# A change to a kernel

A Trainium2 kernel in raw Bass. Each change is traced through the code before it is run; then its result is given, and at the end why.

## The inputs

From the reference program:

~~~python
kernel_name = 'mk_seq_postln_d1_jaxref_r8_452bc5'
~~~

The reference program's inputs, by name, type and shape:

~~~text
L0_attn_x: float32 [4, 1024, 128]
L0_attn_delta: float32 [128, 2, 1]
L0_attn_alpha: float32 [128, 2, 1]
L0_attn_beta: float32 [128, 2, 1]
L0_attn_gamma: float32 [128, 2]
L0_attn_omega: float32 [128]
L0_ffn_router_w: float32 [8, 128]
L0_ffn_router_b: float32 [8]
L0_ffn_w1: float32 [8, 512, 128]
L0_ffn_b1: float32 [8, 512]
L0_ffn_w2: float32 [8, 128, 512]
L0_ffn_b2: float32 [8, 128]
L0_ffn_ln_w: float32 [128]
L0_ffn_ln_b: float32 [128]
~~~

## The kernel

This version passes the check below.

~~~python
import math
from contextlib import ExitStack
import concourse.bass as bass
from concourse import mybir
f32 = mybir.dt.float32
f32r = mybir.dt.float32r
bf16 = mybir.dt.bfloat16
i32 = mybir.dt.int32
ALU = mybir.AluOpType
ACT = mybir.ActivationFunctionType
AX = mybir.AxisListType
P = 128
BATCH, SEQ, D = 4, 1024, 128
T = BATCH * SEQ
E, FF, TOP = 8, 512, 2
FC = FF // P
CH = 2 * P
NCH = T // CH
NT = T // P
CB = SEQ // CH
SCALE = math.sqrt(0.5)
LN_EPS, FFN_EPS = 1e-5, 1e-12
BIG = 3.0e38
GROUPS = [4, 8, 14, 6]
G = len(GROUPS)
T0 = [sum(GROUPS[:g]) for g in range(G + 1)]
SLOTS = [TOP * m + E - 1 for m in GROUPS]
N0 = [sum(SLOTS[:g]) for g in range(G + 1)]
NS = N0[G]
PAIRS = NS // 2
assert T0[G] == NT and NS % 2 == 0 and all(m % 2 == 0 for m in GROUPS)
SCHEDULE = [
    ("A", 0, 2), ("R", 0), ("A", 2, 2),
    ("AC", 0, 2, 4), ("RC", 1, 2), ("AC", 4, 7, 6), ("RC", 2, 11), ("AC", 13, 3, 13), ("RC", 3, 16),
    ("C", 18, 6), ("DC", 24, 6, 0), ("C", 30, 9), ("DC", 39, 7, 6),
    ("D", 13),
]
POOL = [("a", 0), ("w", 0), ("w", 1), ("a", 1), ("w", 2), ("w", 3), ("S", 0, 0, 4), ("a", 2), ("S", 0, 4, 4), ("a", 3), ("a", 4), ("a", 5)]
POOL += [("S", 1, 0, 4), ("a", 6), ("S", 1, 4, 6), ("a", 7), ("S", 1, 10, 6)] + [("a", a) for a in range(8, 13)]
POOL += [("S", 2, 0, 6), ("a", 13), ("S", 2, 6, 6), ("a", 14), ("S", 2, 12, 6), ("a", 15), ("S", 2, 18, 10)]
POOL += [("g", 0), ("g", 1), ("S", 3, 0, 12), ("n", 0), ("n", 1), ("g", 2), ("p", 0), ("n", 2)]
for _d in range(3, 6):
    POOL += [("g", _d), ("p", _d - 2), ("n", _d)]
POOL += [("p", 4), ("p", 5), ("g", 6), ("g", 7), ("n", 6), ("n", 7)]
for _d in range(6, 11):
    POOL += [("p", _d), ("g", _d + 2), ("n", _d + 2)]
POOL += [("p", 11), ("p", 12), ("g", 13), ("n", 13), ("g", 14), ("n", 14), ("p", 13), ("g", 15), ("n", 15)]
POOL += [("p", 14), ("p", 15), ("p", 16)]
PREP_DVE = 12
CONST = 11
def at_least(eng, sem, value):
    if not (isinstance(value, int) and value <= 0):
        eng.wait_ge(sem, value)
def repeat(eng, lo, hi, body):
    if hi - lo <= 1:
        for i in range(lo, hi):
            body(i)
    else:
        with eng.Fori(lo, hi) as i:
            body(i)
def segment(eng, n, body, last_apart=False, first=1):
    for i in range(first):
        body(i)
    hi = n - 1 if last_apart and n > 1 else n
    repeat(eng, first, hi, body)
    if hi < n:
        body(n - 1)
def ema_moe_kernel(nc, xT, prm, rows, rwT, w1T, w2T, b1, b2, out):
    xs_dram = nc.dram_tensor("slots_in", [NS * P, D], f32).ap()
    y_dram = nc.dram_tensor("slots_out", [NS * P, D], f32).ap()
    bias_dram = nc.dram_tensor("bias_parts", [3, E * FF + E * D], bf16).ap()
    ctx = ExitStack()
    with ctx:
        def sb(name, shape, dt=f32):
            return ctx.enter_context(nc.sbuf_tensor(name, shape, dt))
        def sem(name):
            return ctx.enter_context(nc.semaphore(name))
        x_sb = sb("x_sb", [P, T])
        x2 = sb("x2", [P, NT, D])
        w1h, w1l = sb("w1h", [P, E * FF], f32r), sb("w1l", [P, E * FF], f32r)
        w2 = sb("w2", [P, E * FF])
        yg = sb("yg", [P, NCH, 2 * TOP, D])
        stage = yg[:, :, :, :].rearrange("p a b c -> p (a b c)")
        bias = sb("bias", [P, 2, E, FF], bf16)
        b1_rows, b2_rows = (bias[:, k].rearrange("p e f -> p (e f)") for k in range(2))
        bcol = sb("bcol", [P, 40])
        bpart = sb("bpart", [P, 3, 40], bf16)
        prm_sb = sb("prm_sb", [P, 9])
        row_sb = sb("row_sb", [P, E + 2 * D])
        rb, lnw, lnb = row_sb[:, 0:E], row_sb[:, E:E + D], row_sb[:, E + D:E + 2 * D]
        rw_sb, rwc = sb("rw_sb", [P, E]), sb("rwc", [P, E])
        zeros = sb("zeros", [P, 8 * D])
        ident, centre = sb("ident", [P, P]), sb("centre", [P, P])
        ones, before = sb("ones", [P, P], bf16), sb("before", [P, P], bf16)
        power = sb("power", [P, 4])
        pa, q, cf, om = sb("pa", [P, 4]), sb("q", [P, 2]), sb("cf", [P, 2]), sb("om", [P, 1])
        keep = sb("keep", [P, NCH + 1])
        carry = sb("carry", [P, 2])
        h = sb("h", [P, 2, CH])
        t1, t2, v, th, p, s = (sb(n, [P, CH]) for n in ("t1", "t2", "v", "th", "p", "s"))
        st_a, mv_a, ve_a, rs_a = sb("st_a", [P, 2, 6]), sb("mv_a", [P, 2, 2]), sb("ve_a", [P, 2]), sb("rs_a", [P, 2])
        M = max(GROUPS)
        logit = sb("logit", [P, NT, E])
        oh = [sb("oh1", [P, M, E]), sb("oh2", [P, M, E])]
        ra, rk = sb("ra", [P, M, E]), sb("rk", [P, M, E])
        rm = [sb("rm1", [P, M]), sb("rm2", [P, M])]
        rkm, rd, rth = sb("rkm", [P, M]), sb("rd", [P, M]), sb("rth", [P, M])
        both = sb("both", [P, M, E], bf16)
        tot, inc = sb("tot", [P, E, M]), sb("inc", [P, E, M])
        nti, ends, base = sb("nti", [P, E]), sb("ends", [P, E]), sb("base", [P, E])
        fill = sb("fill", [P, E, M])
        spos = sb("spos", [P, M, E])
        slotf = sb("slotf", [P, TOP, M])
        slots = sb("slots", [P, TOP, NT], i32)
        wts = sb("wts", [P, TOP, NT])
        rev = sb("rev", [P, E])
        k128 = sb("k128", [P, M])
        restart = {m: sb(f"restart{m}", [P, E * m]) for m in sorted(set(GROUPS))}
        JM = max(SLOTS)
        jidx, ecmp, esum = sb("jidx", [1, JM]), sb("ecmp", [1, JM, E]), sb("esum", [1, JM])
        eid = sb("eid", [1, PAIRS + 1, 4], i32)
        xs = sb("xs", [P, 2, D])
        xh, xl = sb("xh", [P, 2 * P], f32r), sb("xl", [P, 2 * P], f32r)
        g = [sb(f"g{k}", [P, FF]) for k in range(2)]
        gt = [sb(f"gt{k}", [P, FF]) for k in range(2)]
        y_sb = sb("y_sb", [P, 2, D])
        z, zn, u = sb("z", [P, 2, D]), sb("zn", [P, 2, D]), sb("u", [P, 2, D])
        xb = sb("xb", [P, 2, D])
        o_sb = sb("o_sb", [P, 2, D])
        st_d, mv_d, ve_d, rs_d = sb("st_d", [P, 4, 6]), sb("mv_d", [P, 4, 2]), sb("ve_d", [P, 4]), sb("rs_d", [P, 4])
        def pb(name):
            return ctx.enter_context(nc.psum_tensor(name, [P, 512], f32))
        bank_a, bank_x = pb("bank_a"), pb("bank_x")
        bank_z = [pb(f"bank_z{k}") for k in range(2)]
        bank_g = [pb(f"bank_g{k}") for k in range(2)]
        bank_y = [pb(f"bank_y{k}") for k in range(2)]
        pace = sb("pace", [P, 1])
        stok = bank_a[:, 0:CH]
        raw = bank_a[:, CH:CH + 2 * E]
        prm_in, row_in, rw_in, b_in = sem("prm_in"), sem("row_in"), sem("rw_in"), sem("b_in")
        x_in = [sem(f"x_in{k}") for k in range(4)]
        w_in = [sem(f"w_in{k}") for k in range(4)]
        bias_out, bias_back = sem("bias_out"), sem("bias_back")
        cleared = [sem(f"cleared{k}") for k in range(G)]
        const = sem("const")
        pa_tanh = sem("pa_tanh")
        prep = sem("prep")
        rwc_ps = sem("rwc_ps")
        whigh, wlow = sem("whigh"), sem("wlow")
        h1_ready, h2_ready, carry_ready = sem("h1_ready"), sem("h2_ready"), sem("carry_ready")
        t1_ready, t2_ready, v_ready, th_ready = sem("t1_ready"), sem("t2_ready"), sem("v_ready"), sem("th_ready")
        p_ready, s_ready, stok_ready = sem("p_ready"), sem("s_ready"), sem("stok_ready")
        st_ready, mv_ready, ve_ready, rs_ready = sem("st_ready"), sem("mv_ready"), sem("ve_ready"), sem("rs_ready")
        x2_ready = sem("x2_ready")
        route = sem("route")
        both_ready, counted, rd_ready, rth_ready = sem("both_ready"), sem("counted"), sem("rd_ready"), sem("rth_ready")
        slots_ready, experts_ready = sem("slots_ready"), sem("experts_ready")
        scattered = [sem(f"scattered{k}") for k in range(G)]
        xs_in, xsT_ready, xh_ready, xl_ready = sem("xs_in"), sem("xsT_ready"), sem("xh_ready"), sem("xl_ready")
        z_ready, g_ready, gT_ready = sem("z_ready"), sem("g_ready"), sem("gT_ready")
        gt_ready, y_ready, y_moved = sem("gt_ready"), sem("y_ready"), sem("y_moved")
        y_out = sem("y_out")
        gathering = [sem(f"gathering{k}") for k in range(2)]
        gathered = sem("gathered")
        za_ready, z_done, dst_ready = sem("za_ready"), sem("z_done"), sem("dst_ready")
        dmv_ready, dvar_ready, drs_ready = sem("dmv_ready"), sem("dvar_ready"), sem("drs_ready")
        zn_ready, xb_ready, u_ready = sem("zn_ready"), sem("xb_ready"), sem("u_ready")
        o_ready, o_out = sem("o_ready"), sem("o_out")
        block = ctx.enter_context(nc.Block())
        @block.sync
        def _(sp):
            sp.dma_start(prm_sb[:], prm).then_inc(prm_in, 16)
            XP = T // 4
            sp.dma_start(x_sb[:, 0:XP], xT[:, 0:XP]).then_inc(x_in[0], 16)
            sp.dma_start(rw_sb[:], rwT).then_inc(rw_in, 16)
            sp.dma_start(row_sb[:], rows.to_broadcast([P, E + 2 * D])).then_inc(row_in, 16)
            sp.dma_start(bcol[:, 0:32], b1).then_inc(b_in, 16)
            sp.dma_start(bcol[:, 32:40], b2).then_inc(b_in, 16)
            def clear(gr):
                for n in range(N0[gr], N0[gr + 1], 8):
                    k = min(8, N0[gr + 1] - n)
                    sp.dma_start(xs_dram[n * P:(n + k) * P, :].rearrange("(p r) d -> p (r d)", p=P),
                                 zeros[:, 0:k * D]).then_inc(cleared[gr], 16)
            sp.wait_ge(const, 1)
            clear(0)
            for k in range(2):
                cols = slice(k * 2048, (k + 1) * 2048)
                sp.dma_start(stage[:, cols], w1T[:, cols]).then_inc(w_in[k], 16)
            sp.dma_start(x_sb[:, XP:2 * XP], xT[:, XP:2 * XP]).then_inc(x_in[1], 16)
            sp.wait_ge(prep, PREP_DVE)
            for r in range(3):
                sp.dma_start(bias_dram[r, 0:E * FF].rearrange("(p c) -> p c", p=P),
                             bpart[:, r, 0:32]).then_inc(bias_out, 16)
                sp.dma_start(bias_dram[r, E * FF:].rearrange("(p c) -> p c", p=P),
                             bpart[:, r, 32:40]).then_inc(bias_out, 16)
            for k in range(2):
                cols = slice(k * 2048, (k + 1) * 2048)
                sp.dma_start(w2[:, cols], w2T[:, cols]).then_inc(w_in[2 + k], 16)
            sp.wait_ge(bias_out, 6 * 16)
            sp.wait_ge(const, CONST)
            sp.dma_start(b1_rows[0:3, :], bias_dram[:, 0:E * FF]).then_inc(bias_back, 16)
            sp.dma_start(bias[0:3, 1, :, 0:D], bias_dram[:, E * FF:].rearrange("r (e d) -> r e d", e=E))\
                .then_inc(bias_back, 16)
            for k in range(2, 4):
                sp.dma_start(x_sb[:, k * XP:(k + 1) * XP], xT[:, k * XP:(k + 1) * XP]).then_inc(x_in[k], 16)
            for gr in range(1, G):
                clear(gr)
            def load(b):
                at_least(sp, xsT_ready, b)
                sp.dma_start(xs[:], xs_dram[bass.ds(b * 2 * P, 2 * P), :].rearrange("(k p) d -> p k d", p=P))\
                    .then_inc(xs_in, 16)
            def store_y(b):
                sp.wait_ge(y_moved, 2 * b + 2)
                sp.dma_start(y_dram[bass.ds(b * 2 * P, 2 * P), :].rearrange("(k p) d -> p k d", p=P), y_sb[:])\
                    .then_inc(y_out, 16)
            def store_o(d):
                sp.wait_ge(o_ready, d + 1)
                sp.dma_start(out[bass.ds(d * CH, CH), :].rearrange("(k p) d -> p k d", p=P), o_sb[:])\
                    .then_inc(o_out, 16)
            def group_wait(b):
                for k in range(G):
                    if N0[k] // 2 == b:
                        sp.wait_ge(scattered[k], 16 * TOP * GROUPS[k])
            first_of = [N0[k] // 2 for k in range(G)]
            def pairs(b0, n, d0=None):
                at = b0
                while at < b0 + n:
                    if at + 2 in first_of and at + 2 < PAIRS:
                        group_wait(at + 2)
                    end = at + 1
                    while end < b0 + n and end + 2 not in first_of and (end + 2 < PAIRS) == (at + 2 < PAIRS) \
                            and at >= 1 and (d0 != 0 or at >= b0 + 2):
                        end += 1
                    def body(b, at=at):
                        if at + 2 < PAIRS:
                            load(b + 2)
                        if at >= 1:
                            store_y(b - 1)
                        if d0 is not None and not (d0 == 0 and at < b0 + 2):
                            store_o(b - b0 + d0 - 2)
                    repeat(sp, at, end, body)
                    at = end
            group_wait(0)
            load(0)
            load(1)
            for seg in SCHEDULE:
                if seg[0] in ("C", "AC"):
                    pairs(seg[1], seg[2])
                elif seg[0] == "RC":
                    pairs(seg[2], 2)
                elif seg[0] == "DC":
                    _, b0, n, d0 = seg
                    pairs(b0, n, d0)
                    if b0 + n == PAIRS:
                        store_y(PAIRS - 1)
                elif seg[0] == "D":
                    repeat(sp, seg[1] - 2, NCH, store_o)
            sp.wait_ge(o_out, 16 * NCH)
        @block.gpsimd
        def _(pool):
            pool.memset(zeros[:], 0.0).then_inc(const, 1)
            pool.memset(ident[:], 0.0).then_inc(const, 1)
            pool.memset(ones[:], 1.0).then_inc(const, 1)
            pool.wait_ge(const, 3)
            pool.affine_select(out=ident[:], in_=ident[:], compare_op=ALU.not_equal, fill=1.0, base=0,
                               pattern=[[-1, P]], channel_multiplier=1).then_inc(const, 1)
            pool.affine_select(out=before[:], in_=ones[:], compare_op=ALU.is_gt, fill=0.0, base=0,
                               pattern=[[1, P]], channel_multiplier=-1).then_inc(const, 1)
            pool.memset(power[:], -0.5).then_inc(const, 1)
            imprecise = dict(channel_multiplier=0, allow_small_or_imprecise_dtypes=True)
            pool.iota(rev[:], pattern=[[-1, E]], base=E, **imprecise).then_inc(const, 1)
            pool.iota(k128[:], pattern=[[P, M]], base=0, **imprecise).then_inc(const, 1)
            pool.iota(jidx[:], pattern=[[1, JM]], base=0, **imprecise).then_inc(const, 1)
            pool.memset(b1_rows, 0.0).then_inc(const, 1)
            pool.memset(bias[:, 1, :, 0:D], 0.0).then_inc(const, 1)
            def scatter(gr, k0, n):
                if k0 == 0:
                    pool.wait_ge(slots_ready, gr + 1)
                    pool.wait_ge(cleared[gr], 16 * -(-SLOTS[gr] // 8))
                for k in range(k0, k0 + n):
                    t, top = T0[gr] + k // TOP, k % TOP
                    pool.indirect_dma_start(
                        out=xs_dram, out_offset=bass.IndirectOffsetOnAxis(ap=slots[:, top, t:t + 1], axis=0),
                        in_=x2[:, t, :], in_offset=None, bounds_check=NS * P - 1, oob_is_err=False,
                    ).then_inc(scattered[gr], 16)
            def gather(d):
                written = next(N0[gr + 1] * P for gr in range(G) if 2 * d < T0[gr + 1])
                for gr in range(G):
                    if 2 * d == T0[gr]:
                        pool.wait_ge(y_out, 16 * ((N0[gr + 1] - 1) // 2 + 1))
                if d >= 2:
                    pool.wait_ge(gathering[d % 2], 64 * (d // 2))
                for k in range(2):
                    for top in range(TOP):
                        pool.indirect_dma_start(
                            out=yg[:, d, 2 * k + top, :], out_offset=None, in_=y_dram[0:written, :],
                            in_offset=bass.IndirectOffsetOnAxis(ap=slots[:, top, 2 * d + k:2 * d + k + 1], axis=0),
                            bounds_check=written - 1, oob_is_err=False,
                        ).then_inc(gathering[d % 2], 16)
            def split_low(k):
                cols = slice(k * 1024, (k + 1) * 1024)
                pool.wait_ge(whigh, k // 2 + 1)
                pool.tensor_tensor(w1l[:, cols], stage[:, cols], w1h[:, cols].bitcast(f32), ALU.subtract)\
                    .then_inc(wlow, 1)
            for item in POOL:
                kind, d = item[0], item[1]
                if kind == "w":
                    split_low(d)
                    continue
                if kind == "a":
                    pool.wait_ge(ve_ready, d + 1)
                    pool.tensor_tensor(rs_a[:], ve_a[:], power[:, 0:2], ALU.pow).then_inc(rs_ready, 1)
                elif kind == "S":
                    scatter(*item[1:])
                elif kind == "g":
                    gather(d)
                elif kind == "n":
                    pool.wait_ge(gathering[d % 2], 64 * (d // 2 + 1))
                    pool.engine_nop().then_inc(gathered, 1)
                else:
                    pool.wait_ge(dvar_ready, d + 1)
                    pool.tensor_tensor(rs_d[:], ve_d[:], power[:], ALU.pow).then_inc(drs_ready, 1)
        @block.scalar
        def _(act):
            act.wait_ge(prm_in, 16)
            act.activation(pa[:], prm_sb[:, 0:4], ACT.Tanh, scale=0.5).then_inc(pa_tanh, 1)
            def split_high():
                for k in range(2):
                    cols = slice(k * 2048, (k + 1) * 2048)
                    act.wait_ge(w_in[k], 16)
                    act.activation(w1h[:, cols], stage[:, cols], ACT.Copy).then_inc(whigh, 1)
            def scale_h1(a):
                act.wait_ge(h1_ready, a + 1)
                if isinstance(a, int) and a == 0:
                    act.wait_ge(prep, 6)
                else:
                    act.wait_ge(t2_ready, a)
                act.activation(t1[:], h[:, 0, :], ACT.Copy, scale=cf[:, 0:1]).then_inc(t1_ready, 1)
            def tanh_v(a):
                act.wait_ge(v_ready, a + 1)
                at_least(act, p_ready, a)
                act.activation(th[:], v[:], ACT.Tanh).then_inc(th_ready, 1)
            def high_x(b):
                act.wait_ge(xsT_ready, b + 1)
                act.activation(xh[:], bank_x[:, 0:2 * P], ACT.Copy).then_inc(xh_ready, 1)
            def gelu(n, k):
                act.wait_ge(z_ready, n + 1)
                act.activation(g[k][:], bank_z[k][:], ACT.Gelu).then_inc(g_ready, 1)
            def move_g(n, k):
                act.wait_ge(gT_ready, n + 1)
                act.activation(gt[k][:], bank_g[k][:], ACT.Copy).then_inc(gt_ready, 1)
            def move_y(n, k, first=False):
                act.wait_ge(y_ready, n + 1)
                if k == 0 and not first:
                    act.wait_ge(y_out, 8 * n)
                act.activation(y_sb[:, k, :], bank_y[k][:, 0:D], ACT.Copy).then_inc(y_moved, 1)
            def pair(b, a=None):
                first, last = isinstance(b, int) and b == 0, isinstance(b, int) and b == PAIRS - 1
                if isinstance(a, int) and a == NCH:
                    a = None
                gelu(2 * b, 0)
                if not first:
                    move_g(2 * b - 1, 1)
                if a is not None:
                    scale_h1(a)
                if not last:
                    high_x(b + 1)
                gelu(2 * b + 1, 1)
                move_g(2 * b, 0)
                if a is not None:
                    tanh_v(a)
                if not first:
                    move_y(2 * b - 2, 0, first=isinstance(b, int) and b == 1)
                    move_y(2 * b - 1, 1)
            groups_routed = 0
            for seg in SCHEDULE:
                kind = seg[0]
                if kind == "A":
                    if seg[1] == 0:
                        scale_h1(0)
                        tanh_v(0)
                    repeat(act, seg[1] + 1, seg[1] + seg[2] + 1, lambda a: (scale_h1(a), tanh_v(a)))
                elif kind in ("R", "RC"):
                    gr = seg[1]
                    if kind == "RC":
                        pair(seg[2])
                        pair(seg[2] + 1)
                    if gr == 0:
                        split_high()
                    act.wait_ge(rd_ready, gr + 1)
                    act.activation(rth[:, 0:GROUPS[gr]], rd[:, 0:GROUPS[gr]], ACT.Tanh, scale=0.5)\
                        .then_inc(rth_ready, 1)
                elif kind == "AC":
                    _, b0, n, a0 = seg
                    if b0 == 0:
                        high_x(0)
                    segment(act, n, lambda i, b0=b0, a0=a0: pair(b0 + i, a0 + i + 1), a0 + n == NCH,
                            first=2 if b0 == 0 else 1)
                elif kind == "C":
                    segment(act, seg[2], lambda i, b0=seg[1]: pair(b0 + i), seg[1] + seg[2] == PAIRS)
                elif kind == "DC":
                    _, b0, n, d0 = seg
                    segment(act, n, lambda i, b0=b0: pair(b0 + i), b0 + n == PAIRS)
                    if b0 + n == PAIRS:
                        move_g(NS - 1, 1)
                        move_y(NS - 2, 0)
                        move_y(NS - 1, 1)
        @block.tensor
        def _(pe):
            pe.wait_ge(prep, 7)
            pe.wait_ge(rw_in, 16)
            pe.matmul(bank_a[:, 0:E], centre[:], rw_sb[:], start=True, stop=True).then_inc(rwc_ps, 1)
            pe.wait_ge(prep, 8)
            def turn_s(a):
                pe.wait_ge(s_ready, a + 1)
                at_least(pe, x2_ready, a)
                for k in range(2):
                    pe.transpose(stok[:, k * P:(k + 1) * P], s[:, k * P:(k + 1) * P], ident[:])
                for k in range(2):
                    last = pe.matmul(raw[:, k * E:(k + 1) * E], s[:, k * P:(k + 1) * P], rwc[:], start=True, stop=True)
                last.then_inc(stok_ready, 1)
            def turn_x(b):
                pe.wait_ge(xs_in, 16 * (b + 1))
                at_least(pe, xl_ready, b)
                for k in range(2):
                    last = pe.transpose(bank_x[:, k * P:(k + 1) * P], xs[:, k, :], ident[:])
                last.then_inc(xsT_ready, 1)
            def experts(b):
                _, values = nc.values_load_multi_w_load_instructions(
                    eid[0:1, bass.ds(b, 1), :], engines=[mybir.EngineType.PE], min_val=0, max_val=(E - 1) * FF,
                    skip_runtime_bounds_check_because="counts of experts, kept to E - 1 by a minimum on the chip")
                return values
            def up(b, k, e):
                cols = bass.ds(e, FF)
                if k == 0:
                    pe.wait_ge(xl_ready, b + 1)
                at_least(pe, g_ready, 2 * b + k - 1)
                xhk, xlk = xh[:, k * P:(k + 1) * P], xl[:, k * P:(k + 1) * P]
                zb = bank_z[k][:]
                pe.matmul(zb, xhk, w1h[:, cols], start=True, stop=False)
                pe.matmul(zb, xhk, w1l[:, cols], start=False, stop=False)
                pe.matmul(zb, xlk, w1h[:, cols], start=False, stop=False)
                pe.matmul(zb, ones[:], b1_rows[:, cols], start=False, stop=True).then_inc(z_ready, 1)
            def turn_g(n, k):
                pe.wait_ge(g_ready, n + 1)
                at_least(pe, gt_ready, n - 1)
                for c in range(FC):
                    last = pe.transpose(bank_g[k][:, c * P:(c + 1) * P], g[k][:, c * P:(c + 1) * P], ident[:])
                last.then_inc(gT_ready, 1)
            def down(n, k, e):
                pe.wait_ge(gt_ready, n + 1)
                at_least(pe, y_moved, n - 1)
                yb = bank_y[k][:, 0:D]
                for c in range(FC):
                    pe.matmul(yb, gt[k][:, c * P:(c + 1) * P], w2[:, bass.ds(e + c * P, P)],
                              start=(c == 0), stop=False)
                pe.matmul(yb, ones[:], b2_rows[:, bass.ds(e, D)], start=False, stop=True)\
                    .then_inc(y_ready, 1)
            def pair(b, a=None):
                first, last = isinstance(b, int) and b == 0, isinstance(b, int) and b == PAIRS - 1
                before0, before1, own0, own1 = experts(b)
                up(b, 0, own0)
                if not first:
                    turn_g(2 * b - 1, 1)
                    down(2 * b - 2, 0, before0)
                up(b, 1, own1)
                if not last:
                    turn_x(b + 1)
                turn_g(2 * b, 0)
                if not first:
                    down(2 * b - 1, 1, before1)
                if a is not None:
                    turn_s(a)
            for seg in SCHEDULE:
                kind = seg[0]
                if kind == "A":
                    segment(pe, seg[2], lambda i, a0=seg[1]: turn_s(a0 + i))
                elif kind in ("R", "RC"):
                    gr = seg[1]
                    m = GROUPS[gr]
                    if kind == "RC":
                        pair(seg[2])
                    pe.wait_ge(both_ready, gr + 1)
                    pe.wait_ge(x2_ready, T0[gr + 1] // 2)
                    mm = both[:].rearrange("p t e -> p (t e)")[:, 0:m * E]
                    pe.matmul(bank_a[:, 0:m * E], before[:], mm, start=True, stop=True)
                    pe.matmul(bank_a[:, P:P + m * E], ones[:], mm, start=True, stop=True).then_inc(counted, 1)
                    if kind == "RC":
                        pair(seg[2] + 1)
                    pe.wait_ge(experts_ready, gr + 1)
                elif kind == "AC":
                    _, b0, n, a0 = seg
                    if b0 == 0:
                        turn_x(0)
                        pe.wait_ge(wlow, 4)
                        for k in range(2, 4):
                            pe.wait_ge(w_in[k], 16)
                        pe.wait_ge(bias_back, 32)
                    segment(pe, n, lambda i, b0=b0, a0=a0: pair(b0 + i, a0 + i), first=2 if b0 == 0 else 1)
                elif kind == "C":
                    segment(pe, seg[2], lambda i, b0=seg[1]: pair(b0 + i), seg[1] + seg[2] == PAIRS)
                elif kind == "DC":
                    _, b0, n, d0 = seg
                    segment(pe, n, lambda i, b0=b0: pair(b0 + i), b0 + n == PAIRS)
                    if b0 + n == PAIRS:
                        turn_g(NS - 1, 1)
                        before0, before1, _, _ = experts(PAIRS)
                        down(NS - 2, 0, before0)
                        down(NS - 1, 1, before1)
        @block.vector
        def _(dve):
            steps = [0]
            def prepared(ins):
                ins.then_inc(prep, 1)
                steps[0] += 1
            dve.memset(carry[:], 0.0).then_inc(carry_ready, 1)
            dve.memset(keep[:], 1.0).then_inc(route, 1)
            dve.memset(ve_d[:], 1.0).then_inc(route, 1)
            dve.memset(eid[:], 0).then_inc(route, 1)
            for m in restart:
                dve.memset(restart[m][:], 1.0).then_inc(route, 1)
            ROUTE0 = 3 + len(restart)
            dve.wait_ge(route, ROUTE0)
            dve.memset(keep[:, 0:NCH + 1:CB], 0.0).then_inc(route, 1)
            for m in restart:
                dve.memset(restart[m][:, 0:E * m:m], 0.0).then_inc(route, 1)
            ROUTE0 += 1 + len(restart)
            rc = [ROUTE0]
            def link(ins):
                rc[0] += 1
                ins.then_inc(route, 1)
                dve.wait_ge(route, rc[0])
            dve.wait_ge(pa_tanh, 1)
            prepared(dve.tensor_scalar(pa[:], pa[:], 0.5, 0.5, ALU.mult, ALU.add))
            dve.wait_ge(prep, 1)
            prepared(dve.tensor_tensor(q[:], pa[:, 0:2], pa[:, 2:4], ALU.mult))
            prepared(dve.tensor_tensor(cf[:], pa[:, 0:2], prm_sb[:, 4:6], ALU.mult))
            dve.wait_ge(prep, 3)
            prepared(dve.tensor_scalar(q[:], q[:], -1.0, 1.0, ALU.mult, ALU.add))
            prepared(dve.tensor_scalar(om[:], prm_sb[:, 8:9], 0.5, None, ALU.mult))
            prepared(dve.scalar_tensor_tensor(cf[:], cf[:], 0.5 * SCALE, prm_sb[:, 6:8], ALU.mult, ALU.mult))
            dve.wait_ge(const, 9)
            prepared(dve.tensor_scalar(centre[:], ident[:], -1.0 / D, None, ALU.add))
            dve.wait_ge(rwc_ps, 1)
            prepared(dve.tensor_copy(rwc[:], bank_a[:, 0:E]))
            dve.wait_ge(b_in, 32)
            prepared(dve.tensor_copy(bpart[:, 0, :], bcol[:]))
            dve.wait_ge(prep, 9)
            prepared(dve.tensor_tensor(bcol[:], bcol[:], bpart[:, 0, :], ALU.subtract))
            dve.wait_ge(prep, 10)
            prepared(dve.tensor_copy(bpart[:, 1, :], bcol[:]))
            dve.wait_ge(prep, 11)
            prepared(dve.tensor_tensor(bpart[:, 2, :], bcol[:], bpart[:, 1, :], ALU.subtract))
            dve.wait_ge(prep, PREP_DVE)
            assert steps[0] == PREP_DVE
            def mix_1(a):
                xc = x_sb[:, bass.ds(a * CH, CH)]
                dve.wait_ge(carry_ready, a + 1)
                for n, ready in ((0, h1_ready), (1, h2_ready)):
                    dve.tensor_tensor_scan(h[:, n, :], q[:, n:n + 1].to_broadcast([P, CH]), xc,
                                           carry[:, n:n + 1], ALU.mult, ALU.add).then_inc(ready, 1)
                dve.wait_ge(h2_ready, a + 1)
                dve.tensor_tensor(carry[:], h[:, :, CH - 1], keep[:, bass.ds(a + 1, 1)].to_broadcast([P, 2]),
                                  ALU.mult).then_inc(carry_ready, 1)
            def mix_v(a):
                xc = x_sb[:, bass.ds(a * CH, CH)]
                dve.wait_ge(t1_ready, a + 1)
                dve.scalar_tensor_tensor(t2[:], h[:, 1, :], cf[:, 1:2], t1[:], ALU.mult, ALU.add)\
                    .then_inc(t2_ready, 1)
                dve.wait_ge(t2_ready, a + 1)
                dve.scalar_tensor_tensor(v[:], xc, om[:, 0:1], t2[:], ALU.mult, ALU.add).then_inc(v_ready, 1)
            def mix_2(a):
                xc = x_sb[:, bass.ds(a * CH, CH)]
                dve.wait_ge(th_ready, a + 1)
                dve.scalar_tensor_tensor(p[:], th[:], 1.0, v[:], ALU.add, ALU.mult).then_inc(p_ready, 1)
                dve.wait_ge(p_ready, a + 1)
                dve.tensor_tensor(s[:], p[:], xc, ALU.add).then_inc(s_ready, 1)
            def mix_3(a):
                dve.wait_ge(stok_ready, a + 1)
                for k in range(2):
                    last = dve.bn_stats(st_a[:, k, :], stok[:, k * P:(k + 1) * P])
                last.then_inc(st_ready, 1)
                dve.wait_ge(st_ready, a + 1)
                dve.memset(pace[:], 0.0)
                for k in range(2):
                    last = dve.bn_aggr(mv_a[:, k, :], st_a[:, k, :])
                last.then_inc(mv_ready, 1)
                dve.wait_ge(mv_ready, a + 1)
                dve.tensor_scalar(ve_a[:], mv_a[:, :, 1], LN_EPS, None, ALU.add).then_inc(ve_ready, 1)
            def mix_4(a):
                dve.wait_ge(rs_ready, a + 1)
                for k in range(2):
                    dve.tensor_scalar(logit[:, bass.ds(2 * a + k, 1), :].rearrange("p a e -> p (a e)"),
                                      raw[:, k * E:(k + 1) * E], rs_a[:, k:k + 1], None, ALU.mult)
                for k in range(2):
                    last = dve.tensor_scalar(x2[:, bass.ds(2 * a + k, 1), :].rearrange("p a e -> p (a e)"),
                                             stok[:, k * P:(k + 1) * P], mv_a[:, k, 0:1], rs_a[:, k:k + 1],
                                             ALU.subtract, ALU.mult)
                last.then_inc(x2_ready, 1)
            def route_group(gr, beside=None):
                m, t0 = GROUPS[gr], T0[gr]
                full = [P, m, E]
                lg = logit[:, t0:t0 + m, :]
                o1, o2, wa, wk = (x[:, 0:m, :] for x in (oh[0], oh[1], ra, rk))
                revb = rev[:, :].rearrange("p (a e) -> p a e", a=1).to_broadcast(full)
                def over_e(x):
                    return x[:, 0:m].rearrange("p (t a) -> p t a", a=1).to_broadcast(full)
                def first_max(src, mx, o):
                    link(dve.tensor_reduce(mx[:, 0:m], src, AX.X, ALU.max))
                    link(dve.tensor_tensor(wk, src, over_e(mx), ALU.is_equal))
                    link(dve.tensor_tensor(wk, wk, revb, ALU.mult))
                    link(dve.tensor_reduce(rkm[:, 0:m], wk, AX.X, ALU.max))
                    link(dve.tensor_tensor(o, wk, over_e(rkm), ALU.is_equal))
                if gr == 0:
                    dve.wait_ge(row_in, 16)
                dve.wait_ge(x2_ready, (t0 + m) // 2)
                link(dve.tensor_tensor(lg, lg, rb.rearrange("p (a e) -> p a e", a=1).to_broadcast(full), ALU.add))
                first_max(lg, rm[0], o1)
                link(dve.tensor_scalar(wa, o1, -BIG, 0.5 * BIG, ALU.mult, ALU.add))
                link(dve.tensor_tensor(wa, wa, lg, ALU.min))
                first_max(wa, rm[1], o2)
                dve.tensor_tensor(rd[:, 0:m], rm[0][:, 0:m], rm[1][:, 0:m], ALU.subtract).then_inc(rd_ready, 1)
                dve.tensor_tensor(both[:, 0:m, :], o1, o2, ALU.add).then_inc(both_ready, 1)
                if beside is not None:
                    low_x(beside + 1)
                dve.wait_ge(counted, gr + 1)
                pos = bank_a[:, 0:m * E].rearrange("p (t e) -> p t e", e=E)
                totp = bank_a[:, P:P + m * E].rearrange("p (t e) -> p e t", e=E)
                totg = tot[:].rearrange("p e t -> p (e t)")[:, 0:E * m]
                incg = inc[:].rearrange("p e t -> p (e t)")[:, 0:E * m]
                tot3, inc3 = (x.rearrange("p (e t) -> p e t", t=m) for x in (totg, incg))
                link(dve.tensor_copy(tot3, totp))
                link(dve.tensor_tensor_scan(incg, restart[m][:], totg, 0.0, ALU.mult, ALU.add))
                fill3 = fill[:].rearrange("p e t -> p (e t)")[:, 0:E * m].rearrange("p (e t) -> p e t", t=m)
                link(dve.tensor_tensor(fill3, inc3[:, :, m - 1:m].to_broadcast([P, E, m]),
                                       k128[:, 0:m].rearrange("p (a t) -> p a t", a=1).to_broadcast([P, E, m]),
                                       ALU.is_gt))
                link(dve.tensor_reduce(nti[:], fill3, AX.X, ALU.add))
                link(dve.tensor_tensor_scan(ends[:], ones_e, nti[:], 0.0, ALU.mult, ALU.add))
                link(dve.tensor_tensor(base[:], ends[:], nti[:], ALU.subtract))
                link(dve.tensor_scalar(base[:], base[:], float(P), float(N0[gr] * P), ALU.mult, ALU.add))
                link(dve.tensor_tensor(inc3, inc3, tot3, ALU.subtract))
                link(dve.tensor_tensor(inc3, inc3, base[:].rearrange("p (e a) -> p e a", a=1)
                                       .to_broadcast([P, E, m]), ALU.add))
                link(dve.tensor_tensor(spos[:, 0:m, :], pos, inc3.rearrange("p e t -> p t e"), ALU.add))
                for k, o in enumerate((o1, o2)):
                    link(dve.tensor_tensor(wk, o, spos[:, 0:m, :], ALU.mult))
                    link(dve.tensor_reduce(slotf[:, k, 0:m], wk, AX.X, ALU.add))
                J = SLOTS[gr]
                dve.tensor_copy(slots[:, :, t0:t0 + m], slotf[:, :, 0:m]).then_inc(slots_ready, 1)
                link(dve.tensor_tensor(ecmp[0:1, 0:J, :],
                                       ends[0:1, :].rearrange("p (a e) -> p a e", a=1).to_broadcast([1, J, E]),
                                       jidx[0:1, 0:J].rearrange("p (j a) -> p j a", a=1).to_broadcast([1, J, E]),
                                       ALU.is_le))
                link(dve.tensor_reduce(esum[0:1, 0:J], ecmp[0:1, 0:J, :], AX.X, ALU.add))
                for n0 in (N0[gr], N0[gr] + 1):
                    j0, b, k = n0 - N0[gr], n0 // 2, n0 % 2
                    cnt = (J - j0 + 1) // 2
                    for row, col in ((b, 2 + k), (b + 1, k)):
                        last = dve.tensor_scalar(eid[0:1, row:row + cnt, col], esum[0:1, j0:J:2], float(E - 1),
                                                 float(FF), ALU.min, ALU.mult)
                last.then_inc(experts_ready, 1)
                if beside is not None:
                    low_x(beside + 2)
                dve.wait_ge(rth_ready, gr + 1)
                dve.tensor_scalar(wts[:, 0, t0:t0 + m], rth[:, 0:m], 0.5, 0.5, ALU.mult, ALU.add)
                link(dve.tensor_scalar(wts[:, 1, t0:t0 + m], rth[:, 0:m], -0.5, 0.5, ALU.mult, ALU.add))
            ones_e = restart[min(restart)][:, 1:2].to_broadcast([P, E])
            def low_x(b):
                dve.wait_ge(xh_ready, b + 1)
                dve.tensor_tensor(xl[:], bank_x[:, 0:2 * P], xh[:].bitcast(f32), ALU.subtract).then_inc(xl_ready, 1)
            def close(j):
                apart = isinstance(j, int)
                has_o = not (apart and j < 2)
                has_u = not (apart and (j < 1 or j > NCH))
                has_z = not (apart and j >= NCH)
                if has_o:
                    dve.wait_ge(drs_ready, j)
                    at_least(dve, o_out, 16 * (j - 2))
                    for k in range(2):
                        last = dve.tensor_scalar(o_sb[:, k, :], u[:, k, :], mv_d[:, 2 + k, 0:1],
                                                 rs_d[:, 2 + k:3 + k], ALU.subtract, ALU.mult)
                    last.then_inc(o_ready, 1)
                if has_z:
                    dve.wait_ge(gathered, j + 1)
                    at_least(dve, zn_ready, j)
                    src = [yg[:, bass.ds(j, 1), i, :].rearrange("p a e -> p (a e)") for i in range(4)]
                    w = [[wts[:, top, bass.ds(2 * j + k, 1)] for top in range(2)] for k in range(2)]
                    for k in range(2):
                        xk = x2[:, bass.ds(2 * j + k, 1), :].rearrange("p a e -> p (a e)")
                        last = dve.scalar_tensor_tensor(z[:, k, :], src[2 * k], w[k][0], xk, ALU.mult, ALU.add)
                    last.then_inc(za_ready, 1)
                if has_u:
                    dve.wait_ge(drs_ready, j)
                    dve.wait_ge(zn_ready, j)
                    dve.wait_ge(xb_ready, j)
                    if has_o:
                        dve.wait_ge(o_ready, j - 1)
                    for k in range(2):
                        last = dve.scalar_tensor_tensor(u[:, k, :], zn[:, k, :], rs_d[:, k:k + 1], xb[:, k, :],
                                                        ALU.mult, ALU.add)
                    last.then_inc(u_ready, 1)
                if has_z:
                    dve.wait_ge(za_ready, j + 1)
                    for k in range(2):
                        last = dve.scalar_tensor_tensor(z[:, k, :], src[2 * k + 1], w[k][1], z[:, k, :],
                                                        ALU.mult, ALU.add)
                    last.then_inc(z_done, 1)
                if has_u:
                    dve.wait_ge(u_ready, j)
                    for k in range(2):
                        last = dve.bn_stats(st_d[:, 2 + k, :], u[:, k, :])
                if has_z:
                    dve.wait_ge(z_done, j + 1)
                    for k in range(2):
                        last = dve.bn_stats(st_d[:, k, :], z[:, k, :])
                if not (has_u or has_z):
                    return
                last.then_inc(dst_ready, 1)
                if has_z:
                    dve.tensor_tensor(xb[:], x2[:, bass.ds(2 * j, 2), :],
                                      lnb.rearrange("p (a e) -> p a e", a=1).to_broadcast([P, 2, D]), ALU.add)\
                        .then_inc(xb_ready, 1)
                dve.wait_ge(dst_ready, j + 1)
                dve.memset(pace[:], 0.0)
                for k in range(0 if has_z else 2, 4 if has_u else 2):
                    last = dve.bn_aggr(mv_d[:, k, :], st_d[:, k, :])
                last.then_inc(dmv_ready, 1)
                dve.wait_ge(dmv_ready, j + 1)
                if has_u:
                    last = dve.tensor_scalar(ve_d[:, 2:4], mv_d[:, 2:4, 1], LN_EPS, None, ALU.add)
                if has_z:
                    last = dve.tensor_scalar(ve_d[:, 0:2], mv_d[:, 0:2, 1], FFN_EPS, None, ALU.add)
                last.then_inc(dvar_ready, 1)
                if has_z:
                    for k in range(2):
                        last = dve.scalar_tensor_tensor(zn[:, k, :], z[:, k, :], mv_d[:, k, 0:1], lnw,
                                                        ALU.subtract, ALU.mult)
                    last.then_inc(zn_ready, 1)
            def pair(b, before=None, behind=None):
                if before:
                    before()
                if not (isinstance(b, int) and b == PAIRS - 1):
                    low_x(b + 1)
                if behind:
                    behind()
            for seg in SCHEDULE:
                kind = seg[0]
                if kind in ("A", "AC"):
                    a0 = seg[-1] if kind == "AC" else seg[1]
                    n = seg[2]
                    for k in range(4):
                        if k * SEQ // CH in range(a0 + (a0 > 0), a0 + n + 1):
                            dve.wait_ge(x_in[k], 16)
                    if kind == "AC" and seg[1] == 0:
                        low_x(0)
                    def body(i, kind=kind, a0=a0, b0=seg[1]):
                        a = a0 + i
                        mix_2(a)
                        ahead = not (isinstance(a, int) and a == NCH - 1)
                        if ahead:
                            mix_1(a + 1)
                        if not (isinstance(i, int) and i == 0):
                            mix_4(a - 1)
                        if ahead:
                            mix_v(a + 1)
                        if kind == "AC":
                            pair(b0 + i)
                        mix_3(a)
                    if a0 == 0:
                        mix_1(0)
                        mix_v(0)
                    segment(dve, n, body, a0 + n == NCH)
                    mix_4(a0 + n - 1)
                elif kind == "R":
                    route_group(seg[1])
                elif kind == "RC":
                    route_group(seg[1], beside=seg[2])
                elif kind == "C":
                    segment(dve, seg[2], lambda i, b0=seg[1]: pair(b0 + i), seg[1] + seg[2] == PAIRS)
                elif kind == "DC":
                    _, b0, n, d0 = seg
                    segment(dve, n, lambda i, b0=b0, d0=d0: pair(b0 + i, behind=lambda: close(d0 + i)),
                            b0 + n == PAIRS, first=3 if d0 == 0 else 1)
                else:
                    repeat(dve, seg[1], NCH, close)
                    close(NCH)
                    close(NCH + 1)
_INS = ["xT", "prm", "rows", "rwT", "w1T", "w2T", "b1", "b2"]
def kernel(**inputs):
    import numpy as np
    import concourse.bacc as bacc
    from concourse.bass_utils import run_bass_kernel_spmd
    x = {k: np.asarray(v) for k, v in inputs.items()}
    x = {k.replace("L0_attn_", "").replace("L0_ffn_", ""): v for k, v in x.items()}
    laid = {
        "xT": x["x"].reshape(T, D).T,
        "prm": np.concatenate([x[k].reshape(D, -1) for k in ("delta", "alpha", "beta", "gamma", "omega")], axis=1),
        "rows": np.concatenate([x[k].reshape(1, -1) for k in ("router_b", "ln_w", "ln_b")], axis=1),
        "rwT": x["router_w"].T,
        "w1T": x["w1"].transpose(2, 0, 1).reshape(D, E * FF),
        "w2T": x["w2"].reshape(E, D, FC, P).transpose(3, 0, 2, 1).reshape(P, E * FF),
        "b1": x["b1"].reshape(P, E * FF // P),
        "b2": x["b2"].reshape(P, E * D // P),
    }
    nc = bacc.Bacc("TRN2", target_bir_lowering=False, num_devices=1)
    arrays, args = {}, []
    for name in _INS:
        a = np.ascontiguousarray(laid[name])
        arrays[f"in_{name}"] = a
        args.append(nc.dram_tensor(f"in_{name}", a.shape, mybir.dt.from_np(a.dtype), kind="ExternalInput").ap())
    args.append(nc.dram_tensor("out_0", (T, D), f32, kind="ExternalOutput").ap())
    ema_moe_kernel(nc, *args)
    r = run_bass_kernel_spmd(nc, [arrays], core_ids=[0])
    return r.results[0]["out_0"].reshape(BATCH, SEQ, D)
~~~

## The check

Each version is built for the chip and then run in the instruction-level simulator with its race detector on. The run must end, and the outputs must be finite and agree with the reference within bounds. A version can fail by a data race, a semaphore race, a deadlock, NaN or inf, wrong values, a read of memory that it has not written, or a refusal by the build. The simulator fills memory that was never written with NaN and refuses most reads of bytes that still belong to an earlier tile. The race detector takes semaphore waits and drains, with what follows from them, as order. Queue order serves between TensorE's matmuls and transposes, except in the row-tile case below; on another engine it does not order a compute instruction's write after an earlier compute instruction's read, whatever the distance. It also counts as data races, when nothing orders them, two engines on one PSUM bank and 32-partition quadrant, reads included; two matmuls from different row tiles of one tiling mode into one bank and quadrant; and two Pool instructions in which different Q7 cores both read or both write the same 16 partitions, the cores being counted from each operand's start partition. A wait on an engine's compute instruction covers its earlier compute instructions. Most reads of SBUF or PSUM bytes last written under another tensor's name are refused, padding included.

## Change 1, to the kernel above

~~~diff
--- before.py
+++ after.py
@@ -30,22 +30,22 @@
 PAIRS = NS // 2
 assert T0[G] == NT and NS % 2 == 0 and all(m % 2 == 0 for m in GROUPS)
 SCHEDULE = [
-    ("A", 0, 2), ("R", 0), ("A", 2, 2),
-    ("AC", 0, 2, 4), ("RC", 1, 2), ("AC", 4, 7, 6), ("RC", 2, 11), ("AC", 13, 3, 13), ("RC", 3, 16),
-    ("C", 18, 6), ("DC", 24, 6, 0), ("C", 30, 9), ("DC", 39, 7, 6),
+    ("A", 0, 2), ("R", 0), ("A", 2, 3),
+    ("AC", 0, 1, 5), ("RC", 1, 1), ("AC", 3, 7, 6), ("RC", 2, 10), ("AC", 12, 3, 13), ("RC", 3, 15),
+    ("C", 17, 7), ("DC", 24, 6, 0), ("C", 30, 9), ("DC", 39, 7, 6),
     ("D", 13),
 ]
-POOL = [("a", 0), ("w", 0), ("w", 1), ("a", 1), ("w", 2), ("w", 3), ("S", 0, 0, 4), ("a", 2), ("S", 0, 4, 4), ("a", 3), ("a", 4), ("a", 5)]
-POOL += [("S", 1, 0, 4), ("a", 6), ("S", 1, 4, 6), ("a", 7), ("S", 1, 10, 6)] + [("a", a) for a in range(8, 13)]
-POOL += [("S", 2, 0, 6), ("a", 13), ("S", 2, 6, 6), ("a", 14), ("S", 2, 12, 6), ("a", 15), ("S", 2, 18, 10)]
-POOL += [("g", 0), ("g", 1), ("S", 3, 0, 12), ("n", 0), ("n", 1), ("g", 2), ("p", 0), ("n", 2)]
-for _d in range(3, 6):
-    POOL += [("g", _d), ("p", _d - 2), ("n", _d)]
-POOL += [("p", 4), ("p", 5), ("g", 6), ("g", 7), ("n", 6), ("n", 7)]
+POOL = [("a", 0), ("a", 1)] + [("w", k) for k in range(4)]
+POOL += [("S", 0, 0, 3), ("a", 2), ("S", 0, 3, 5), ("a", 3), ("a", 4), ("a", 5)]
+POOL += [("S", 1, 0, 7), ("a", 6), ("S", 1, 7, 6), ("a", 7), ("S", 1, 13, 3)] + [("a", a) for a in range(8, 13)]
+POOL += [("S", 2, 0, 8), ("a", 13), ("S", 2, 8, 6), ("a", 14), ("S", 2, 14, 6), ("a", 15), ("S", 2, 20, 8)]
+POOL += [("g", 0), ("g", 1), ("S", 3, 0, 12)] + [("g", d) for d in range(2, 6)] + [("n", d) for d in range(6)]
+POOL += [("p", d) for d in range(6)]
+POOL += [("g", 6), ("g", 7), ("n", 6)]
 for _d in range(6, 11):
-    POOL += [("p", _d), ("g", _d + 2), ("n", _d + 2)]
-POOL += [("p", 11), ("p", 12), ("g", 13), ("n", 13), ("g", 14), ("n", 14), ("p", 13), ("g", 15), ("n", 15)]
-POOL += [("p", 14), ("p", 15), ("p", 16)]
+    POOL += [("g", _d + 2), ("p", _d), ("n", _d + 1)]
+POOL += [("p", 11), ("n", 12), ("p", 12), ("g", 13), ("g", 14), ("n", 13), ("g", 15), ("p", 13), ("n", 14),
+         ("p", 14), ("n", 15), ("p", 15), ("p", 16)]
 PREP_DVE = 12
 CONST = 11
 def at_least(eng, sem, value):
@@ -59,7 +59,7 @@
         with eng.Fori(lo, hi) as i:
             body(i)
 def segment(eng, n, body, last_apart=False, first=1):
-    for i in range(first):
+    for i in range(min(first, n)):
         body(i)
     hi = n - 1 if last_apart and n > 1 else n
     repeat(eng, first, hi, body)
~~~

### Trace

1. The hunks.
 - SCHEDULE moves expert pairs by one: ("A", 2, 3), ("AC", 0, 1, 5), ("RC", 1, 1), ("AC", 3, 7, 6), ("RC", 2, 10), ("AC", 12, 3, 13), ("RC", 3, 15), ("C", 17, 7). All five engines' order follows it.
 - POOL reorders `rs_a` powers, w1 splits, scatters, gathers, `gathered` nops and `rs_d` powers. It touches `yg`, `xs_dram`, `wlow`, `scattered`, `gathering`, `gathered`, `drs_ready`.
 - `segment` uses `range(min(first, n))`.

2. Constants: SLOTS = 15, 23, 35, 19; N0 = 0, 15, 38, 73, 92; T0 = 0, 4, 12, 26, 32; PAIRS = 46; NCH = 16. Pairs run 0, 1-2, 3-9, 10-11, 12-14, 15-16, 17-23, 24-29, 30-38, 39-45: each once. Chunks run 0-1, 2-4, 5, 6-12, 13-15: all 16. Routes come after chunks 1, 5, 12, 15, as `x2_ready` counts of 2, 6, 13, 16 need.

3. Does `segment` with n = 1 and first = 2 behave? `min(2, 1)` runs body(0) only; hi = 1; `repeat(eng, 2, 1, body)` has hi - lo = -1, so `range(2, 1)` is empty, and `hi < n` is false. One trip on ScalarE and TensorE. Without the min, pair 1 would have run twice, so the hunk is needed.

4. Pair 1 needs special handling on ScalarE: `first=isinstance(b, int) and b == 1`. It now comes from RC as `pair(seg[2])` with the integer 1, so `move_y(0, 0, first=True)` skips the y_out wait. `not first` terms for pair 1 are true, so `move_g(1, 1)` runs. This closes.

5. VectorE around the seam. A 2,3: body(0), then a Fori over i = 1, 2, so chunks 2, 3, 4, mixing ahead to chunk 5, then `mix_4(4)`. AC: `low_x(0)`, body(0) with a = 5: mix_2(5), mix_1(6), no mix_4 (chunk 4 is done), mix_v(6), low_x(1), mix_3(5); then mix_4(5). RC 1 with beside = 1 does low_x(2) and low_x(3), and AC at 3 goes on with low_x(4). No `xl_ready` is skipped or doubled.
 Input waits: range(3, 6) has 4, so `x_in[1]` is waited for before mix_1(4); range(6, 7) has none, and chunk 6 lies in that same quarter; range(7, 14) has 8 and 12. Each quarter is waited for once, before its first read.

6. ScalarE: `repeat(act, 3, 6)` does scale_h1/tanh_v 3, 4, 5; pair(0, 6), then pair(3, 7) to pair(9, 13), pair(12, 14), pair(13, 15), pair(14, 16) with a set to None. Chunks 0-15 once each. TensorE: turn_s 2, 3, 4, pair(0, 5), pair(3, 6) to pair(9, 12), pair(12, 13) to pair(14, 15). Consistent.

7. Can the seam cycle? TensorE's turn_x(0) needs load(0), hence `scattered[0]` at 128. Pool: a0, a1, w0-w3, three scatters, a2, five scatters. a2 needs mix_3(2), fed by turn_s(2), before turn_x(0). w0 needs `whigh`, after tanh_v(2), which needs mix_v(2) in body a = 1, after mix_4(0) and so after a0. Moving a1 ahead of w0 only waits on mix_3(1), which needs no w. a3 and a4 follow scatters whose waits (`slots_ready` 1, `cleared[0]`) are already met. a5 needs turn_s(5) at the end of pair(0, 5); that pair's turn_x(1) needs only load(1). The S1 wait, `slots_ready` 2, needs mix_4(5), served by a5, which comes first in POOL. No cycle.

8. RC 1: TensorE finishes pair 1, waits `both_ready` 2 and `x2_ready` 6, counts, then pair(2), whose up waits `xl_ready` 3; low_x(2) is issued after `both` and before the `counted` wait. Its high_x(2) is in ScalarE's pair(1). low_x(3) follows `experts_ready` and uses high_x(3) in pair(2). Before the `rd_ready` wait, ScalarE's move_y(2, 0) needs y_out 16, from store_y(0). The SP queue's pairs(1, 2) is a Fori over 1, 2: load(3), store_y(0), load(4), store_y(1). Fine.

9. Loads at group borders. `first_of` = 0, 7, 19, 36. pairs(3, 7): at 3 stops at 5 because 7 is in `first_of`; at 5 waits `scattered[1]` for 256. Pool's S1 counts 7 + 6 + 3 = 16 scatters, the last after a7, which needs turn_s(7) in pair 4. Pair 4 needs load(5) only, so load(7) cannot block it. pairs(17, 7): at 17 waits `scattered[2]` = 448; scatters 8 + 6 + 6 + 8 = 28, the last after a15 in pair 14. S0 is 3 + 5 = 8, S3 is 12. Totals match.
 Expert ids: group 1 first used at pair 7, routed at 1-2; group 2 at 19, routed at 10-11; group 3 at 36, routed at 15-16. Each waits `experts_ready` first.

10. Do gathers before nops make a semaphore race? g2 waits gathering[0] ≥ 64 and g4 waits ≥ 128, so at most one gather per semaphore is in flight. n0 then waits 64, already observed; n2 waits 128; n4 waits 192 with only g0, g2, g4 issued, exactly 192. Odd side the same: n5 waits 192 from g1, g3, g5. The Trainium skill says only the full count shows that DMA data landed, and each wait is the sum of all increments then issued or one already observed. Later: n6 waits 256 after g6; n7 waits 256, after g8 on the other semaphore; n12 waits 448 after seven even gathers; n13 448 with g13 the seventh odd; n14 512, n15 512. Unambiguous.

11. Do the rearranged nops and powers cycle with `close`? n0 now follows g2, which waits y_out 16*19: store_y(18) at iteration 19, while close(0) first blocks VectorE at pair 24. S3's `slots_ready` 4 needs RC 3, at pairs 15-16. p0-p5 wait close(0)-close(5), all of whose `gathered` values were given by n0-n5. g6 waits 16*37: store_y(36) at iteration 37, while close(6) is at pair 39. Middle: g8, p6, n7: close(7) needs p6 and n7. End: p11, n12, so close(12) at pair 45 has both; p12; g13 waits all 46 stores. store_y(45) comes after store_o(10), needing close(12), which needs nothing past n12. Then n13 serves close(13), p13, n14, p14, n15, p15, p16. Counts: 16 g, 16 n, 17 p, 16 a, each in order.

12. Races by the new order: each gather writes its own `yg[:, d]`. g0's overwrite of `stage` is ordered by y_out 128, which descends from TensorE's `wlow` 4 wait, so Pool's own reads and ScalarE's are covered. g2-g5 read rows below 38*128, pairs 0-18, all waited for. `rs_a` at a1 waits mix_3(1), behind mix_4(0) on VectorE. Bank_a still changes hands through `x2_ready`, `counted`, `experts_ready`. No new operand or shape appears.

13. Weighing: no fault followed from any step. The riskiest new access is the burst g2-g5 ahead of n0, closed by `pool.wait_ge(gathering[d % 2], 64 * (d // 2))` and the y_out wait at d = 2. The forecast is a pass, with an unseen deadlock the residual risk.

Verdict before the run: it passes the check (chance of passing: 93 in 100).

### Result

The version passed the check.

## Why change 1 passed

A near version deadlocked:

~~~text
DeadlockException: Deadlock detected!
simulate(): machine quiescent with 17 timeline(s) still parked — deadlock:
  core 0 I-1145: parked on SemWait { wait: SyncWait { sync_type: semaphore, id: 124, ant_name: Some("h1_ready"), wait_mode: sem_ge_imm, wait_value: Some(8), wait_reg: None }, receive_overhead_ns: 4 }
  core 0 I-1842: parked on SemWait { wait: SyncWait { sync_type: semaphore, id: 132, ant_name: Some("s_ready"), wait_mode: sem_ge_imm, wait_value: Some(7), wait_reg: None }, receive_overhead_ns: 12 }
[cut]
~~~

From that version to this one:

~~~diff
--- before.py
+++ after.py
@@ -60,5 +60,5 @@
             body(i)
 def segment(eng, n, body, last_apart=False, first=1):
-    for i in range(first):
+    for i in range(min(first, n)):
         body(i)
     hi = n - 1 if last_apart and n > 1 else n
~~~

The place most likely to break is the shortened first mixed segment, ("AC", 0, 1, 5). It has n = 1, while ScalarE and TensorE still pass `first=2 if b0 == 0`. `for i in range(min(first, n)):` keeps it to one trip. `repeat(eng, 2, 1, body)` then runs nothing, and pair 1 comes once, from RC.

With `range(first)` those two engines also run body(1). On ScalarE that is pair(1, 7), whose `scale_h1(7)` waits for `h1_ready` 8. On TensorE it is pair(1, 6), whose `turn_s(6)` waits for `s_ready` 7. Both values stand in the message.

VectorE uses first=1. It runs only chunk 5, mixing ahead to chunk 6, so `h1_ready` stops at 7 and `s_ready` at 6. It then enters route_group(1), where `low_x(2)` waits for `xh_ready` 3. ScalarE's `high_x(2)` stands behind `scale_h1(7)`, so VectorE likely parks there; the cut message does not show it. Chunk 6's `mix_2` comes only in the next AC, and none of the three can advance.

The rule comes from the code, and the message confirms it: in this kernel every engine that calls `segment` for a SCHEDULE entry must run the same trips of it. The kernel before the change had n = 2 here, equal to first, so the missing bound did no harm.

On a chip. No chip run of this version is shown, and a pass in the simulator leaves that open.

The trace in hindsight. The forecast was right. Step 3 decided it: `min(2, 1)` gives one trip, and without it "pair 1 would have run twice", which the near version's two parked waits bear out. Step 1 is false in "All five engines' order follows it": the Pool block loops over `POOL` and does not read SCHEDULE, so four engines follow it. Recounted without error: chunk and pair coverage, scatters 8, 16, 28 and 12, y_out thresholds for 8, 19, 37 and 46 stores, and gathering values up to 512. The pass settles, for the simulator, the residual doubt over an unseen deadlock in the reordered POOL list. No step rested on left-out lines.

To carry over. When a schedule change shortens a segment, compare its length with the number of peeled first trips on every engine that calls `segment` for it, and count that all those engines run the same trips, since an extra trip on two of them waits for semaphore values the third has not yet produced.
